# A change to a kernel

A Trainium2 kernel in raw Bass. Each change is traced through the code before it is run; then its result is given, and at the end why.

## The inputs

From the reference program:

~~~python
kernel_name = 'mk_conv_seq_d2_conv_nchw256_44d5bb'
~~~

The reference program's inputs, by name, type and shape:

~~~text
x: float32 [4, 256, 64, 64]
L0_conv_wq: float32 [32, 256]
L0_conv_bq: float32 [32]
L0_conv_wk: float32 [32, 256]
L0_conv_bk: float32 [32]
L0_conv_wv: float32 [256, 256]
L0_conv_bv: float32 [256]
L0_conv_gamma: float32 [1]
L1_conv_norm_g: float32 [256]
L1_conv_norm_b: float32 [256]
L1_conv_in_w: float32 [772, 256]
L1_conv_conv_w: float32 [512, 4]
L1_conv_conv_b: float32 [512]
L1_conv_dt_bias: float32 [4]
L1_conv_A_log: float32 [4]
L1_conv_Dp: float32 [4]
L1_conv_rms_w: float32 [256]
L1_conv_out_w: float32 [256, 256]
L1_conv_se1_w: float32 [64, 256]
L1_conv_se1_b: float32 [64]
L1_conv_se2_w: float32 [256, 64]
L1_conv_se2_b: float32 [256]
~~~

## The kernel

This version passes the check below. Parts that the changes do not touch are left out, as marked.

~~~python
from contextlib import ExitStack
import concourse.bass as bass
from concourse import mybir
ALU = mybir.AluOpType
ACT = mybir.ActivationFunctionType
AX = mybir.AxisListType
F32 = mybir.dt.float32
F16 = mybir.dt.float16
I32 = mybir.dt.int32
P = 128
B, C, N = 4, 256, 4096
CH = C // P
D = C // 8
BLK = 512
NB = N // BLK
QT = BLK // P
KT = N // P
KB = N // BLK
NST, HD, NH = 128, 64, 4
CONVD = C + 2 * NST
CM = CONVD // P
TAPS = 4
HALO = TAPS - 1
TH = QT * NH
RING = 4
P32S = 2
PSHIFT = 14 * 0.6931471805599453
MROW = 256.0
STK = 3 * D
VW = C + 2
EXPMASK = 0x7F800000
ONEBITS = 127 << 23
FILLS = ([("xT", 0)] * 2 + [("x1T", 0)] * 2 + [("uT", 0)] * 2 + [("dt", 1)] + [("xbc", 0)] * CM
         + [("z", 0)] * 2 + [("dAT", 1), ("cumT", 1)] + [("xsB", 0)] * QT
         + [("cb", 1), ("y", 1), ("st", 1)] * QT + [("yT", 0)] * 2 + [("out", 0)] * 2)
NF = len(FILLS)
FIRST = {}
for _n, (_name, _e) in enumerate(FILLS):
    FIRST.setdefault(_name, _n)
PER_EMPTIER = [sum(1 for _, e in FILLS if e == who) for who in (0, 1)]
AT_NORM, AT_X1T, AT_UT, AT_DT = 0, 1, 3, 4
AT_XBC, AT_Z, AT_DAT, AT_CUM = 5, 9, 10, 11
AT_XSB = 12
AT_CHUNK, CHUNK_STEPS = 13, 3
AT_RMS, AT_YT, AT_OUT = 27, 29, 30
NO_MAX, TWO_MAX = (0, 6, KT - 2, KT - 1), (15, 18, 21, 24)
MAX_TILES, _n = [], 0
for _k in range(KT):
    _m = 0 if _k in NO_MAX else 2 if _k in TWO_MAX else 1
    MAX_TILES.append(list(range(_n, _n + _m)))
    _n += _m
assert _n == KT
def fill_of(name, k=0):
    return FIRST[name] + (3 * k if name in ("cb", "y", "st") else k)
def emptied_count(f):
    return sum(1 for _, e in FILLS[:f + 1] if e == FILLS[f][1])
def conv_attention_mamba_kernel(nc, x, wqkT, bqk, wvT, wv, gamma, inT, wqk, conv_w, conv_b,
                                dt_bias, A_log, Dp, outT, se1T, se1_b, se2T, columns, out):
    ctx = ExitStack()
    with ctx:
        def sb(name, shape, dt=F32):
            return ctx.enter_context(nc.sbuf_tensor(name, shape, dt))
        def ps(name):
            return ctx.enter_context(nc.psum_tensor(name, [P, 512], F32))
        def sem(name):
            return ctx.enter_context(nc.semaphore(name))
        x_sb = sb("x_sb", [P, CH, N])
        img = sb("img", [P, CH, N])
        v_hi = sb("v_hi", [P, KT, VW], F16)
        v_lo = sb("v_lo", [P, KT, VW], F16)
        qk_hi = sb("qk_hi", [2 * D, BLK], F16)
        qk_lo = sb("qk_lo", [2 * D, BLK], F16)
        kstack = sb("kstack", [STK + 2, N], F16)
        q_next = sb("q_next", [STK + 2, BLK], F16)
        q_cur = sb("q_cur", [STK + 2, BLK], F16)
        wqkT_sb = sb("wqkT_sb", [P, CH, 2 * D])
        wvT_sb = sb("wvT_sb", [P, CH, C])
        inT_sb = sb("inT_sb", [P, CH, 2 * C + 2 * NST + NH])
        outT_sb = sb("outT_sb", [P, CH, C])
        se1T_sb = sb("se1T_sb", [P, CH, C // 4])
# ... lines 81 to 83 left out
        se1b = sb("se1b", [C // 4, 1])
        cw = sb("cw", [P, CM, TAPS])
        cb = sb("cb", [P, CM])
        bqk_sb = sb("bqk_sb", [2 * D, 1])
        gam = sb("gam", [P, 1])
# ... lines 89 to 92 left out
        dcol = sb("dcol", [P, NH])
        ident = sb("ident", [P, P])
        identh = sb("identh", [P, P], F16)
        zrow = sb("zrow", [TH, P])
        wnat = img[:, 0, 0:4 * C]
# ... lines 98 to 105 left out
        qkf = sb("qkf", [2 * D, BLK])
        p32 = sb("p32", [P, P32S, BLK])
        p_hi = sb("p_hi", [P, RING, BLK], F16)
        p_lo = sb("p_lo", [P, RING, BLK], F16)
        maxes = sb("maxes", [P, QT, KB])
        mcol = sb("mcol", [P, 2, QT])
# ... lines 112 to 123 left out
        nwi = nw[:, :, :].bitcast(I32)
        xbc = sb("xbc", [P, CM, HALO + BLK])
        acc_c = sb("acc_c", [P, CM, BLK])
        th = xp[:, 1]
        zh = sb("zh", [P, QT, C])
# ... lines 129 to 142 left out
        S = sb("S", [P, C])
# ... lines 144 to 156 left out
        rows_d = nc.dram_tensor("rows_d", (TH * P,), F32, kind="Internal").ap()
        hi_d = nc.dram_tensor("hi_d", (2 * D, N), F16, kind="Internal").ap()
        lo_d = nc.dram_tensor("lo_d", (2 * D, N), F16, kind="Internal").ap()
        tot_d = nc.dram_tensor("tot_d", (TH,), F32, kind="Internal").ap()
        w_loaded = sem("w_loaded")
        ident_ready = sem("ident_ready")
        consts_ready = sem("consts_ready")
        wmax_ready = sem("wmax_ready")
# ... lines 165 to 186 left out
        exp_done = sem("exp_done")
        hi_done = sem("hi_done")
        lo_done = sem("lo_done")
        pv_done = sem("pv_done")
        x1_done = sem("x1_done")
        xb_ready = sem("xb_ready")
# ... lines 193 to 233 left out
        settled = sem("settled")
        from_one = [ident_ready, consts_ready, wmax_ready, wmax_all, prep_done,
                    x_loaded, xmax_ready, xmax_all, scales_ready, xp_ready, qk_filled,
                    qk_emptied, v_filled, v_hi_done, v_lo_done, qk_stored, k_loaded,
                    q_loaded, mx_ready, max_done, m_ready, m_filled, q_next_done,
                    q_cur_ready, et_ready, exp_done, hi_done, lo_done, pv_done,
                    x1_done, xb_ready, filled, act_emptied, dve_emptied, u_ready,
                    halo_done, tap0_done, conv_done, tanh_done, silu_done, zt_done,
# ... lines 242 to 250 left out
        def n_emptied(g, f):
            return g * PER_EMPTIER[FILLS[f][1]] + emptied_count(f) + 1
        def n_filled(g, f):
            return g * NF + f + 2
        def bank(f):
            return pl[f % 2]
        def settle(e):
            e.sem_inc(settled, 1)
        @block.sync
        def _(e):
            def batch_start(b):
                e.wait_ge(final_done, b * CH * 2 + 1)
                settle(e)
                for h in range(CH):
                    e.dma_start(x_sb[:, h, :], xv[b, :, h, :]).then_inc(x_loaded, 16)
                with e.Fori(0, NB) as j:
                    e.wait_ge(qk_emptied, b * NB + j + 2)
                    settle(e)
                    for dst, src in ((hi_d, qk_hi), (lo_d, qk_lo)):
                        e.dma_start(dst[:, bass.ds(j * BLK, BLK)], src[:, :]).then_inc(qk_stored, 16)
                e.wait_ge(qk_stored, (b + 1) * NB * 32 + 1)
                e.wait_ge(et_ready, b * NB * KT + 1)
                settle(e)
                for src, row in ((hi_d, 0), (lo_d, D), (hi_d, 2 * D)):
                    e.dma_start(kstack[row:row + D, :], src[D:2 * D, :]).then_inc(k_loaded, 16)
            def load_q(g, i):
                e.wait_ge(q_cur_ready, g + 1)
                settle(e)
                for src, row in ((hi_d, 0), (hi_d, D), (lo_d, 2 * D)):
                    e.dma_start(q_next[row:row + D, :], src[0:D, bass.ds(i * BLK, BLK)])\
                        .then_inc(q_loaded, 16)
            def decay_rows(g):
                e.wait_ge(rows_ready, g + 2)
                e.dma_start(rows_d.rearrange("(r i) -> r i", i=P), dAr[:, :]).then_inc(rows_stored, 16)
                e.wait_ge(cum_ready, g + 2)
                e.dma_start(tot_d.rearrange("(r a) -> r a", a=1), cumr[:, P - 1:P]).then_inc(rows_stored, 16)
                e.wait_ge(rows_stored, (g + 1) * 32 + 1)
                e.wait_ge(filled, g * NF + fill_of("z", 1) + 2)
                settle(e)
                e.wait_ge(scan_done, g * QT + 1)
                e.wait_ge(Sd_ready, g * QT + 1)
                e.dma_start(dAb, rows_d.partition_broadcast(P)).then_inc(rows_loaded, 16)
                e.dma_start(totb[:, :], tot_d.partition_broadcast(P)).then_inc(rows_loaded, 16)
            with e.Fori(0, B) as b:
                batch_start(b)
                load_q(b * NB, 0)
                load_q(b * NB + 1, 1)
                with e.Fori(1, NB - 1) as i:
                    load_q(b * NB + i + 1, i + 1)
                    decay_rows(b * NB + i - 1)
                decay_rows(b * NB + NB - 2)
                decay_rows(b * NB + NB - 1)
                for n in range(CH * 2):
                    h, half = n // 2, n % 2
                    e.wait_ge(final_done, b * CH * 2 + n + 2)
                    settle(e)
                    e.dma_start(ov[b, :, h, half * (N // 2):(half + 1) * (N // 2)],
                                img[:, h, half * (N // 2):(half + 1) * (N // 2)]).then_inc(out_stored, 16)
            e.wait_ge(out_stored, B * CH * 2 * 16 + 1)
        @block.gpsimd
        def _(e):
            for semaphore in from_one:
                e.sem_inc(semaphore, 1)
            e.memset(ident[:, :], 0.0)
            e.memset(identh[:, :], 0.0)
            e.memset(v_hi[:, :, :], 1.0)
            e.memset(v_lo[:, :, :], 0.0)
            e.drain()
            e.memset(kstack[STK:STK + 2, :], -MROW)
            e.drain()
            e.memset(wnat, 0.0)
            e.memset(wmax[:, :], 0.0)
            e.drain()
            for m in (ident, identh):
                e.affine_select(out=m[:, :], in_=m[:, :], compare_op=ALU.not_equal, fill=1.0, base=0,
                                pattern=[[-1, P]], channel_multiplier=1)
            e.drain().then_inc(ident_ready, 1)
            wdmas = [(wqkT_sb[:, :, :], wqkT.rearrange("(h p) n -> p h n", p=P)),
                     (wvT_sb[:, :, :], wvT.rearrange("(h p) n -> p h n", p=P)),
                     (inT_sb[:, :, :], inT.rearrange("(h p) n -> p h n", p=P)),
                     (outT_sb[:, :, :], outT.rearrange("(h p) n -> p h n", p=P)),
                     (se1T_sb[:, :, :], se1T.rearrange("(h p) n -> p h n", p=P)),
                     (se2T_sb[:, :], se2T),
                     (cw[:, :, :], conv_w.rearrange("(m p) k -> p m k", p=P)),
                     (cb[:, :], conv_b),
                     (bqk_sb[:, :], bqk.rearrange("(p a) -> p a", a=1)),
                     (se1b[:, :], se1_b.rearrange("(p a) -> p a", a=1)),
                     (gam[:, :], gamma.partition_broadcast(P)),
                     (dtb[:, :], dt_bias.partition_broadcast(P)),
                     (alog[:, :], A_log.partition_broadcast(P)),
                     (dcol[:, :], Dp.partition_broadcast(P)),
                     (wnat[:, 0:2 * C].rearrange("p (h n) -> p h n", h=2), wv.rearrange("(h p) n -> p h n", p=P)),
                     (wnat[0:D, 2 * C:3 * C], wqk[0:D, :]),
                     (wnat[0:D, 3 * C:4 * C], wqk[D:2 * D, :]),
                     (wmax[0:D, 3:4], bqk[0:D].rearrange("(p a) -> p a", a=1)),
                     (wmax[0:D, 4:5], bqk[D:2 * D].rearrange("(p a) -> p a", a=1))]
            wdmas.append((cols[:, :, :], columns))
            for dst, src in wdmas:
                e.dma_start(dst, src).then_inc(w_loaded, 16)
            e.wait_ge(w_loaded, 16 * len(wdmas))
            e.drain().then_inc(consts_ready, 1)
            e.wait_ge(wmax_ready, 2)
            e.partition_all_reduce(wmaxa[:, :], wmax[:, :], P, bass.bass_isa.ReduceOp.absmax).then_inc(wmax_all, 1)
            def batch_start(b):
                e.wait_ge(xmax_ready, b + 2)
                settle(e)
                e.partition_all_reduce(xmaxa[:, :], xmax[:, :], P, bass.bass_isa.ReduceOp.max).then_inc(xmax_all, 1)
                e.wait_ge(filled, b * NB * NF + 1)
                settle(e)
                e.memset(S[:, :], 0.0).then_inc(state_zero, 1)
                with e.Fori(0, NB // 2) as jj:
                    for r in range(2):
                        j = jj * 2 + r
                        e.wait_ge(x_loaded, (b + 1) * CH * 16 + 1)
                        e.wait_ge(v_filled, b * NB * 2 + j * 2 - (2 if r else 0) + 1)
                        settle(e)
                        e.tensor_copy(xp[:, r, :, :], x_sb[:, :, bass.ds(j * BLK, BLK)]).then_inc(xp_ready, 1)
            def source_weights(g, c):
                e.wait_ge(scan_done, g * QT + max(c - 1, 0) + 1)
                e.tensor_tensor(idt[:, c % 2], ident[:, :].unsqueeze(1).to_broadcast([P, NH, P]),
                                dt16[:, c * NH:(c + 1) * NH].unsqueeze(2).to_broadcast([P, NH, P]),
                                ALU.mult).then_inc(idt_ready, 1)
            def skip_product(g, c):
                e.wait_ge(act_emptied, n_emptied(g, fill_of("xsB", c)))
                e.wait_ge(y1_ready, g * QT + c + 1)
                e.tensor_tensor(xd[:, :].rearrange("p (h d) -> p h d", h=NH),
                                xsB[:, c, 0:C].rearrange("p (h d) -> p h d", h=NH),
                                dcol[:, :].unsqueeze(2).to_broadcast([P, NH, HD]), ALU.mult).then_inc(xd_ready, 1)
            def layer1(g):
                for m in range(CM):
                    e.wait_ge(act_emptied, n_emptied(g, fill_of("xbc", m)))
                    e.wait_ge(filled, g * NF + 1)
                    settle(e)
                    e.tensor_scalar(acc_c[:, m, :], xbc[:, m, HALO:HALO + BLK], cw[:, m, HALO:TAPS], cb[:, m:m + 1],
                                    ALU.mult, ALU.add).then_inc(tap0_done, 1)
                e.wait_ge(dt_ready, g + 2)
                source_weights(g, 0)
                skip_product(g, 0)
                for c in range(QT):
                    e.wait_ge(lt_ready, g * QT + c + 2)
                    e.wait_ge(S_ready, g * QT + c + 1)
                    e.tensor_tensor(xw[:, :].rearrange("p (h d) -> p h d", h=NH),
                                    xsB[:, c, 0:C].rearrange("p (h d) -> p h d", h=NH),
                                    lt[:, :, P - 1:P].to_broadcast([P, NH, HD]), ALU.mult).then_inc(xw_ready, 1)
                    e.wait_ge(rows_loaded, (g + 1) * 32 + 1)
                    e.tensor_tensor(Sd[:, :].rearrange("p (h d) -> p h d", h=NH),
                                    S[:, :].rearrange("p (h d) -> p h d", h=NH),
                                    totb[:, c * NH:(c + 1) * NH].unsqueeze(2).to_broadcast([P, NH, HD]),
                                    ALU.mult).then_inc(Sd_ready, 1)
                    if c + 1 < QT:
                        source_weights(g, c + 1)
                    e.wait_ge(y1_ready, g * QT + c + 2)
                    e.wait_ge(zs_done, g + 2)
                    e.tensor_tensor(yt[:, 0, :], yt[:, 0, :], yt[:, 1, :], ALU.add)
                    e.drain()
                    e.tensor_tensor(y[:, c, :], yt[:, 0, :], zt[:, c, :], ALU.mult).then_inc(y_ready, 1)
                    if c + 1 < QT:
                        skip_product(g, c + 1)
            with e.Fori(0, B) as b:
                batch_start(b)
                with e.Fori(0, NB) as i:
                    layer1(b * NB + i)
        @block.scalar
        def _(e):
            e.wait_ge(wmax_ready, 2)
            e.activation(arow[:, :], alog[:, :], ACT.Exp).then_inc(prep_done, 1)
            def batch_start(b):
                e.wait_ge(scales_ready, b + 2)
                e.wait_ge(pv_done, b * NB * KT + RING + 1)
                settle(e)
                with e.Fori(0, NB) as j:
                    for t in range(2):
                        e.wait_ge(v_filled, b * NB * 2 + j * 2 + t + 2)
                        settle(e)
                        e.activation(v_hi[:, bass.ds(j * 4 + t * 2, 2), 0:C],
                                     pl[t][:, :].rearrange("p (n c) -> p n c", n=2), ACT.Copy,
                                     scale=sc[:, 0:1]).then_inc(v_hi_done, 1)
            def exp_tile(g, k):
                e.wait_ge(et_ready, g * KT + k + 2)
                e.wait_ge(lo_done, g * KT + k + 2)
                e.activation(p32[:, k % P32S, :], p_et[:, :], ACT.Exp).then_inc(exp_done, 1)
            def hi_tile(g, k):
                e.wait_ge(exp_done, g * KT + k + 2)
                e.wait_ge(pv_done, g * KT + k + 2)
                e.activation(p_hi[:, k % RING, :], p32[:, k % P32S, :], ACT.Copy).then_inc(hi_done, 1)
            def attention(g, i, more, behind):
                for k in range(KT):
                    if k + 1 < KT:
                        hi_tile(g, k + 1)
                    if k + 2 < KT:
                        exp_tile(g, k + 2)
                    if behind:
                        layer1(g - 1, i - 1, k)
                residual(g, i, more)
            def residual(g, i, more):
                e.wait_ge(filled, g * NF + 1)
                settle(e)
                for h in range(CH):
                    e.activation(xb[:, h, :], x_sb[:, h, bass.ds(i * BLK, BLK)], ACT.Identity,
                                 bias=gbv[:, h:h + 1]).then_inc(xb_ready, 1)
                if more:
                    exp_tile(g + 1, 0)
                    hi_tile(g + 1, 0)
                for k in range(2):
                    if more and k == 1:
                        exp_tile(g + 1, 1)
                    f = fill_of("xT", k)
                    e.wait_ge(filled, n_filled(g, f))
                    e.wait_ge(x1_done, (g + 1) * QT + 1)
                    e.activation(xT[:, 2 * k:2 * k + 2, :], bank(f)[:, :].rearrange("p (t c) -> p t c", t=2),
                                 ACT.Copy).then_inc(act_emptied, 1)
            def layer1(g, i, k):
                if AT_X1T <= k < AT_X1T + CH:
                    h = k - AT_X1T
# ... lines 465 to 474 left out
                if k == AT_DT:
                    e.wait_ge(dtabs_ready, g + 2)
                    e.activation(dtt[:, 2, :], dtt[:, 1, :], ACT.Exp, scale=-1.0).then_inc(dtexp_done, 1)
                if AT_XBC <= k < AT_XBC + CM:
                    m = k - AT_XBC
                    f = fill_of("xbc", m)
# ... lines 481 to 484 left out
                if k == AT_XBC + 3:
                    e.wait_ge(dt_ready, g + 2)
                    e.activation(dA16[:, :], dtt[:, 7, :], ACT.Exp).then_inc(dA_done, 1)
                if AT_XBC + 2 <= k < AT_XBC + 2 + CM:
                    m = k - AT_XBC - 2
                    e.wait_ge(conv_done, g * CM + m + 2)
                    e.wait_ge(silu_done, g * CM + max(m - 1, 0) + 1)
                    e.activation(th[:, m % 2, :], acc_c[:, m, :], ACT.Tanh).then_inc(tanh_done, 1)
                if AT_Z <= k < AT_Z + 2:
# ... lines 494 to 518 left out
                if k == AT_OUT:
                    for h in range(CH):
# ... lines 521 to 525 left out
                        e.activation(img[:, h, bass.ds(i * BLK, BLK)], bank(f)[:, :], ACT.Copy,
                                     accum_out=pool1[:, h:h + 1]).then_inc(act_emptied, 1)
            with e.Fori(0, B) as b:
                batch_start(b)
                def halo_count(g):
                    return g + b + 1
                def stored_count(g):
                    return b * CH * 2 * 16
                exp_tile(b * NB, 0)
                hi_tile(b * NB, 0)
                exp_tile(b * NB, 1)
                attention(b * NB, 0, True, False)
                with e.Fori(1, NB - 1) as i:
                    attention(b * NB + i, i, True, True)
                attention(b * NB + NB - 1, NB - 1, False, True)
                for k in range(KT):
                    layer1(b * NB + NB - 1, NB - 1, k)
                e.wait_ge(se1_filled, b + 2)
                e.activation(hdn[:, :], pl[0][0:C // 4, 0:1], ACT.Relu, bias=se1b[:, :]).then_inc(hdn_ready, 1)
# ... lines 545 to 550 left out
        def _(e):
            e.wait_ge(ident_ready, 2)
            e.wait_ge(consts_ready, 2)
            e.sem_inc(pv_done, RING)
            e.sem_inc(x1_done, QT)
            def projections(b):
# ... lines 557 to 559 left out
                settle(e)
                with e.Fori(0, NB // 2) as jj:
                    for r in range(2):
                        j = jj * 2 + r
# ... lines 564 to 577 left out
            def max_tile(g, n):
                e.wait_ge(max_done, g * KT + n + 1)
                if n == 0:
                    e.wait_ge(q_loaded, (g + 1) * 48 + 1)
                    e.wait_ge(q_next_done, g + 1)
                q, kb = n // KB, n % KB
                e.matmul(p_mx[:, :], q_next[0:STK, q * P:(q + 1) * P], kstack[0:STK, kb * BLK:(kb + 1) * BLK],
                         start=True, stop=True).then_inc(mx_ready, 1)
            def max_rows(g):
                e.wait_ge(m_ready, g + 2)
                for t in range(QT):
                    mm = e.matmul(p_mx[STK:STK + 2, t * P:(t + 1) * P], mparts[:, t, :], identh[:, :],
                                  start=True, stop=True)
                mm.then_inc(m_filled, 1)
            def energies(g, k):
                e.wait_ge(exp_done, g * KT + k + 1)
                e.matmul(p_et[:, :], kstack[:, k * P:(k + 1) * P], q_cur[:, :],
                         start=True, stop=True).then_inc(et_ready, 1)
            def values(g, k):
                e.wait_ge(hi_done, g * KT + k + 2)
                r = k % RING
                for t in range(QT):
# ... lines 600 to 603 left out
                    e.matmul(acc[t][:, 0:C], p_hi[:, r, t * P:(t + 1) * P], v_lo[:, k, 0:C],
                             start=False, stop=False, skip_group_check=True)
                e.wait_ge(lo_done, g * KT + k + 1 + P32S + 1)
                for t in range(QT):
                    mm = e.matmul(acc[t][:, 0:C + 1], p_lo[:, r, t * P:(t + 1) * P], v_hi[:, k, 0:C + 1],
                                  start=False, stop=(k == KT - 1))
                mm.then_inc(pv_done, 1)
            def attention(g, more, behind):
                for k in range(KT):
                    if k + 2 < KT:
                        energies(g, k + 2)
                    if more:
                        for n in MAX_TILES[k][:1]:
                            max_tile(g + 1, n)
                        if k == KT - 1:
                            max_rows(g + 1)
                    if behind:
                        layer1_early(g - 1, k)
                    values(g, k)
                    if more:
                        for n in MAX_TILES[k][1:]:
                            max_tile(g + 1, n)
                    if behind:
                        layer1(g - 1, k)
                if more:
                    first_energies(g + 1)
                residual(g, more)
            def first_energies(g):
                e.wait_ge(q_cur_ready, g + 2)
                energies(g, 0)
            def begin(g, f):
                if f >= 2:
                    e.wait_ge(dve_emptied if FILLS[f - 2][1] else act_emptied, n_emptied(g, f - 2))
                else:
                    e.wait_ge(act_emptied, g * PER_EMPTIER[0] + 1)
                return bank(f)
            def residual(g, more):
                for k in range(2):
                    if more and k == 1:
                        energies(g + 1, 1)
                    f = fill_of("xT", k)
                    o = begin(g, f)
                    e.wait_ge(xb_ready, (g + 1) * CH + 1)
                    for t in range(2):
                        for h in range(CH):
                            mm = e.transpose(o[:, t * C + h * P:t * C + (h + 1) * P],
                                             xb[:, h, (2 * k + t) * P:(2 * k + t + 1) * P], ident[:, :])
                    mm.then_inc(filled, 1)
            def turn(g, f, src, h):
                o = begin(g, f)
                for t in range(QT):
                    mm = e.transpose(o[:, t * P:(t + 1) * P], src[:, t, h * P:(h + 1) * P], ident[:, :])
                mm.then_inc(filled, 1)
            def layer1_early(g, k):
                for c in range(QT):
                    if k == AT_CHUNK + CHUNK_STEPS * c + 1:
                        f = fill_of("cb", c)
                        o = begin(g, f)
                        e.matmul(o[:, 0:P], xc[:, 2, c * P:(c + 1) * P], xc[:, 3, c * P:(c + 1) * P],
                                 start=True, stop=True).then_inc(filled, 1)
            def layer1(g, k):
                if AT_X1T <= k < AT_X1T + CH:
                    e.wait_ge(x1_done, (g + 2) * QT + 1)
# ... lines 667 to 671 left out
                if k == AT_DT:
# ... lines 673 to 679 left out
                    mm.then_inc(filled, 1)
                if AT_XBC <= k < AT_XBC + CM:
                    m = k - AT_XBC
                    f = fill_of("xbc", m)
# ... lines 684 to 697 left out
                if k == AT_DAT:
                    f = fill_of("dAT")
                    o = begin(g, f)
                    e.wait_ge(dA_done, g + 2)
                    e.transpose(o[0:TH, 0:P], dA16[:, :], ident[:, :]).then_inc(filled, 1)
                if k == AT_CUM:
                    f = fill_of("cumT")
                    o = begin(g, f)
                    e.wait_ge(cum_ready, g + 2)
                    settle(e)
                    e.transpose(o[:, 0:TH], cumr[:, :], ident[0:TH, 0:TH]).then_inc(filled, 1)
                if AT_XSB <= k < AT_XSB + 2:
                    for c in range(2 * (k - AT_XSB), 2 * (k - AT_XSB) + 2):
                        f = fill_of("xsB", c)
                        o = begin(g, f)
                        e.wait_ge(silu_done, (g + 1) * CM + 1)
                        for m in range(CM - 1):
                            mm = e.transpose(o[:, m * P:(m + 1) * P], xc[:, m, c * P:(c + 1) * P], ident[:, :])
                        mm.then_inc(filled, 1)
                for c in range(QT):
                    if k == AT_CHUNK + CHUNK_STEPS * c + 2:
# ... lines 719 to 722 left out
                        e.wait_ge(S_ready, g * QT + c + 1)
                        e.matmul(o[:, C:2 * C], xc[:, 3, c * P:(c + 1) * P], S[:, :], start=True, stop=True)
                        e.wait_ge(mt_ready, g * QT + c + 2)
                        for h in range(NH):
                            mm = e.matmul(o[:, h * HD:(h + 1) * HD], mt[:, h, :], xsB[:, c, h * HD:(h + 1) * HD],
                                          start=True, stop=True)
                        mm.then_inc(filled, 1)
                        f = fill_of("st", c)
                        o = begin(g, f)
                        e.wait_ge(xw_ready, g * QT + c + 2)
                        e.matmul(o[:, 0:C], xsB[:, c, C:C + NST], xw[:, :], start=True, stop=True).then_inc(filled, 1)
                if k == AT_YT:
                    e.wait_ge(yn_ready, g + 2)
                    for h in range(CH):
                        turn(g, fill_of("yT", h), x1, h)
                if k == AT_OUT:
                    e.wait_ge(act_emptied, n_emptied(g, fill_of("yT", 1)))
                    for m in range(CH):
# ... lines 741 to 745 left out
                        mm.then_inc(filled, 1)
            with e.Fori(0, B) as b:
                projections(b)
                e.wait_ge(k_loaded, (b + 1) * 48 + 1)
                for n in range(KT):
                    max_tile(b * NB, n)
                max_rows(b * NB)
                first_energies(b * NB)
                energies(b * NB, 1)
                def zero_count(g):
                    return b + 1
                attention(b * NB, True, False)
                with e.Fori(1, NB - 1) as i:
                    attention(b * NB + i, True, True)
                attention(b * NB + NB - 1, False, True)
                for k in range(KT):
                    layer1_early(b * NB + NB - 1, k)
                    layer1(b * NB + NB - 1, k)
                e.wait_ge(pooled_ready, b + 2)
                e.wait_ge(act_emptied, (b + 1) * NB * PER_EMPTIER[0] + 1)
                for h in range(CH):
                    mm = e.matmul(pl[0][0:C // 4, 0:1], se1T_sb[:, h, :], pools[:, h:h + 1],
                                  start=(h == 0), stop=(h == CH - 1))
                mm.then_inc(se1_filled, 1)
                e.wait_ge(hdn_ready, b + 2)
                for h in range(CH):
                    mm = e.matmul(pl[1][:, h:h + 1], se2T_sb[:, h * P:(h + 1) * P], hdn[:, :],
                                  start=True, stop=True)
                mm.then_inc(se2_filled, 1)
        @block.vector
        def _(e):
            v = nc.vector
            e.wait_ge(consts_ready, 2)
            v.tensor_reduce(wmax[:, 0:1], wnat[:, 0:2 * C], AX.X, ALU.max, apply_absolute_value=True)
            v.tensor_reduce(wmax[:, 1:2], wnat[:, 2 * C:3 * C], AX.X, ALU.max, apply_absolute_value=True)
            v.tensor_reduce(wmax[:, 2:3], wnat[:, 3 * C:4 * C], AX.X, ALU.max, apply_absolute_value=True)
            v.tensor_scalar(alog[:, :], alog[:, :], 80.0, None, ALU.min)
            v.tensor_scalar(gbv[:, :], bvcol, gam[:, 0:1], None, ALU.mult)
            v.tensor_scalar(cw[:, :, :], cw[:, :, :], 0.5, None, ALU.mult)
            v.tensor_scalar(cb[:, :], cb[:, :], 0.5, None, ALU.mult)
            e.drain().then_inc(wmax_ready, 1)
            e.wait_ge(prep_done, 2)
            v.tensor_scalar(arow[:, :], arow[:, :], -1.0, None, ALU.mult)
            e.wait_ge(wmax_all, 2)
            e.drain()
            e.sem_inc(lo_done, P32S)
            def scales(b):
                for h in range(CH):
                    e.wait_ge(x_loaded, (b + 1) * CH * 16 + 1)
                    v.tensor_reduce(xmax[:, h:h + 1], x_sb[:, h, :], AX.X, ALU.max, apply_absolute_value=True)
                e.drain().then_inc(xmax_ready, 1)
                e.wait_ge(xmax_all, b + 2)
                v.tensor_reduce(sc[:, 1:2], xmaxa[:, :], AX.X, ALU.max)
                e.drain()
                v.tensor_scalar(sc[:, 1:2], sc[:, 1:2], float(C), None, ALU.mult)
                e.drain()
                v.tensor_scalar(sc[:, 2:5], wmaxa[:, 0:3], sc[:, 1:2], 1e-30, ALU.mult, ALU.max)
                e.drain()
                v.tensor_tensor(sc[:, 3:5], sc[:, 3:5], wmaxa[:, 3:5], ALU.add)
                e.drain()
                v.tensor_scalar(sci[:, 2:5], sc[:, 2:5].bitcast(I32), EXPMASK, None, ALU.bitwise_and)
                e.drain()
                v.tensor_scalar(sc[:, 0:1].bitcast(I32), sci[:, 2:3], -1.0, float((2 * 127 + 14) << 23),
                                ALU.mult, ALU.add)
                v.tensor_tensor(sci[:, 5:6], sci[:, 4:5], sci[:, 3:4], ALU.subtract)
                e.drain()
                v.tensor_scalar(sci[:, 6:7], sci[:, 5:6], 0.5, float(ONEBITS), ALU.mult, ALU.add)
# ... lines 813 to 822 left out
            def split_projections(b):
                e.wait_ge(k_loaded, b * 48 + 1)
                e.wait_ge(q_loaded, b * NB * 48 + 1)
                e.wait_ge(pv_done, b * NB * KT + RING + 1)
                settle(e)
                with e.Fori(0, NB) as j:
                    e.wait_ge(qk_filled, b * NB + j + 2)
                    v.tensor_scalar(qkf[:, :], p_et[0:2 * D, :], bqk_sb[:, :], qkscale[:, :], ALU.add, ALU.mult)
# ... lines 831 to 834 left out
                    v.tensor_tensor(qk_lo[:, :], qkf[:, :], qk_hi[:, :],
                                    ALU.subtract).then_inc(qk_emptied, 1)
                    for t in range(2):
                        e.wait_ge(v_hi_done, b * NB * 2 + j * 2 + t + 2)
                        settle(e)
                        v.scalar_tensor_tensor(v_lo[:, bass.ds(j * 4 + t * 2, 2), 0:C],
                                               pl[t][:, :].rearrange("p (n c) -> p n c", n=2), sc[:, 0:1],
                                               v_hi[:, bass.ds(j * 4 + t * 2, 2), 0:C],
                                               ALU.mult, ALU.subtract).then_inc(v_lo_done, 1)
            def max_tile(g, n):
                e.wait_ge(mx_ready, g * KT + n + 2)
                v.tensor_reduce(maxes[:, n // KB, n % KB:n % KB + 1], p_mx[:, :], AX.X, ALU.max)\
                    .then_inc(max_done, 1)
            def max_parts(g):
                e.drain()
                v.tensor_reduce(mcol[:, 0, :], maxes[:, :, :], AX.X, ALU.max)
                e.drain()
                v.tensor_scalar(mcol[:, 1, :], mcol[:, 0, :], -PSHIFT, 1.0 / MROW, ALU.add, ALU.mult)
                e.drain()
                v.tensor_copy(mparts[:, :, 0], mcol[:, 1, :])
                e.drain()
                v.tensor_tensor(mparts[:, :, 1], mcol[:, 1, :], mparts[:, :, 0], ALU.subtract)\
                    .then_inc(m_ready, 1)
            def next_queries(g):
                e.wait_ge(m_filled, g + 2)
                v.tensor_copy(q_next[STK:STK + 2, :], p_mx[STK:STK + 2, :]).then_inc(q_next_done, 1)
                e.wait_ge(et_ready, g * KT + 1)
                e.wait_ge(q_next_done, g + 2)
                v.tensor_copy(q_cur[:, :], q_next[:, :]).then_inc(q_cur_ready, 1)
            def lo_tile(g, k):
                e.wait_ge(hi_done, g * KT + k + 2)
                e.wait_ge(pv_done, g * KT + k + 2)
                v.tensor_tensor(p_lo[:, k % RING, :], p32[:, k % P32S, :], p_hi[:, k % RING, :],
                                ALU.subtract).then_inc(lo_done, 1)
            def attention(g, more, behind):
                lo_tile(g, 0)
                if behind:
                    output0(g - 1)
                for k in range(KT):
                    if more:
                        for n in MAX_TILES[k][:1]:
                            max_tile(g + 1, n)
                        if k == KT - 1:
                            next_queries(g + 1)
                    if k + 1 < KT:
                        lo_tile(g, k + 1)
                    if more:
                        for n in MAX_TILES[k][1:]:
                            max_tile(g + 1, n)
                        if k == KT - 3:
                            max_parts(g + 1)
                    if behind:
                        layer1(g - 1, k)
            def rsqrt_guess(src, scale, eps):
                v.tensor_scalar(nw[:, 0, :], src, scale, eps, ALU.mult, ALU.add)
                e.drain()
                v.tensor_scalar(nwi[:, 1, :], nwi[:, 0, :], 1, None, ALU.logical_shift_right)
                v.tensor_scalar(nw[:, 2, :], nw[:, 0, :], -0.5, None, ALU.mult)
                e.drain()
                v.tensor_scalar(nwi[:, 3, :], nwi[:, 1, :], -1.0, float(0x5F3759DF), ALU.mult, ALU.add)
            def newton(steps):
                for _ in range(steps):
                    e.drain()
                    v.tensor_tensor(nw[:, 0, :], nw[:, 3, :], nw[:, 3, :], ALU.mult)
                    e.drain()
                    v.tensor_tensor(nw[:, 1, :], nw[:, 0, :], nw[:, 2, :], ALU.mult)
                    e.drain()
                    v.scalar_tensor_tensor(nw[:, 3, :], nw[:, 1, :], 1.5, nw[:, 3, :], ALU.add, ALU.mult)
                e.drain()
            def output0(g):
                e.wait_ge(pv_done, (g + 1) * KT + RING + 1)
                e.wait_ge(act_emptied, n_emptied(g, fill_of("xT", 1)))
                for t in range(QT):
                    v.reciprocal(rden[:, 0, t:t + 1], acc[t][:, C:C + 1])
                e.drain()
                v.tensor_scalar(rden[:, 1, :], rden[:, 0, :], sc[:, 7:8], None, ALU.mult)
                e.drain()
                for t in range(QT):
                    v.scalar_tensor_tensor(x1[:, t, :], acc[t][:, 0:C], rden[:, 1, t:t + 1], xT[:, t, :],
                                           ALU.mult, ALU.add).then_inc(x1_done, 1)
            def layer1(g, k):
                if k == AT_NORM:
                    e.drain()
# ... lines 918 to 926 left out
                if k == AT_NORM + 2:
                    newton(1)
                    for t in range(QT):
                        ins = v.tensor_scalar(u[:, t, :], x1[:, t, :], mv[:, t, 0:1], nw[:, 3, t:t + 1],
                                              ALU.subtract, ALU.mult)
                    ins.then_inc(u_ready, 1)
                if k == AT_DT:
# ... lines 934 to 958 left out
                if k == AT_XBC + 2:
# ... lines 960 to 963 left out
                    v.tensor_tensor(dtt[:, 7, :].rearrange("p (t h) -> p t h", h=NH),
                                    dt16[:, :].rearrange("p (t h) -> p t h", h=NH),
                                    arow[:, :].unsqueeze(1).to_broadcast([P, QT, NH]), ALU.mult).then_inc(dt_ready, 1)
                if AT_XBC + 1 <= k < AT_XBC + 1 + CM:
                    m = k - AT_XBC - 1
                    e.wait_ge(tap0_done, g * CM + m + 2)
                    for j in range(HALO - 1, -1, -1):
                        ins = v.scalar_tensor_tensor(acc_c[:, m, :], xbc[:, m, j:j + BLK], cw[:, m, j:j + 1],
# ... lines 972 to 974 left out
                    ins.then_inc(conv_done, 1)
                if k == AT_XBC + CM:
                    e.drain()
                    v.tensor_copy(xbc[:, :, 0:HALO], xbc[:, :, BLK:BLK + HALO]).then_inc(halo_done, 1)
# ... lines 979 to 988 left out
                if k == AT_CUM:
                    f = fill_of("cumT")
                    e.wait_ge(filled, n_filled(g, f))
                    v.tensor_copy(cum16[:, :], bank(f)[:, 0:TH]).then_inc(dve_emptied, 1)
                if AT_XBC + 3 <= k < AT_XBC + 3 + CM:
                    m = k - AT_XBC - 3
                    e.wait_ge(tanh_done, g * CM + m + 2)
                    v.scalar_tensor_tensor(xc[:, m, :], th[:, m % 2, :], 1.0, acc_c[:, m, :], ALU.add, ALU.mult)\
                        .then_inc(silu_done, 1)
# ... lines 998 to 1046 left out
            e.drain()
            with e.Fori(0, B) as b:
                scales(b)
                v.memset(pools[:, :], 0.0)
# ... lines 1051 to 1072 left out
def kernel(**inputs):
# ... lines 1074 to 1094 left out
    for name, v in arrs.items():
        v = _np.ascontiguousarray(v)
        arrays[f"in_{name}_dram"] = v
        args.append(nc.dram_tensor(f"in_{name}_dram", v.shape, _mybir.dt.from_np(v.dtype), kind="ExternalInput").ap())
    shape = arrs["x"].shape
    args.append(nc.dram_tensor("out_0_dram", shape, _mybir.dt.float32, kind="ExternalOutput").ap())
# ... lines 1101 to 1104 left out
~~~

## The check

Each version is built for the chip and then run in the instruction-level simulator with its race detector on. The run must end, and the outputs must be finite and agree with the reference within bounds. A version can fail by a data race, a semaphore race, a deadlock, NaN or inf, wrong values, a read of memory that it has not written, or a refusal by the build. The simulator fills memory that was never written with NaN and refuses most reads of bytes that still belong to an earlier tile.

## Change 1, to the kernel above

~~~diff
--- before.py
+++ after.py
@@ -43,13 +43,14 @@
 AT_XSB = 12
 AT_CHUNK, CHUNK_STEPS = 13, 3
 AT_RMS, AT_YT, AT_OUT = 27, 29, 30
-NO_MAX, TWO_MAX = (0, 6, KT - 2, KT - 1), (15, 18, 21, 24)
+NO_MAX, TWO_MAX = (0, 6, KT - 2, KT - 1), (3, 4, 26, 29)
 MAX_TILES, _n = [], 0
 for _k in range(KT):
     _m = 0 if _k in NO_MAX else 2 if _k in TWO_MAX else 1
     MAX_TILES.append(list(range(_n, _n + _m)))
     _n += _m
 assert _n == KT
+POOL_LOW = range(7, 13)
 def fill_of(name, k=0):
     return FIRST[name] + (3 * k if name in ("cb", "y", "st") else k)
 def emptied_count(f):
@@ -311,20 +312,9 @@
         def _(e):
             for semaphore in from_one:
                 e.sem_inc(semaphore, 1)
-            e.memset(ident[:, :], 0.0)
-            e.memset(identh[:, :], 0.0)
-            e.memset(v_hi[:, :, :], 1.0)
-            e.memset(v_lo[:, :, :], 0.0)
-            e.drain()
-            e.memset(kstack[STK:STK + 2, :], -MROW)
-            e.drain()
             e.memset(wnat, 0.0)
             e.memset(wmax[:, :], 0.0)
             e.drain()
-            for m in (ident, identh):
-                e.affine_select(out=m[:, :], in_=m[:, :], compare_op=ALU.not_equal, fill=1.0, base=0,
-                                pattern=[[-1, P]], channel_multiplier=1)
-            e.drain().then_inc(ident_ready, 1)
             wdmas = [(wqkT_sb[:, :, :], wqkT.rearrange("(h p) n -> p h n", p=P)),
                      (wvT_sb[:, :, :], wvT.rearrange("(h p) n -> p h n", p=P)),
                      (inT_sb[:, :, :], inT.rearrange("(h p) n -> p h n", p=P)),
@@ -347,6 +337,15 @@
             wdmas.append((cols[:, :, :], columns))
             for dst, src in wdmas:
                 e.dma_start(dst, src).then_inc(w_loaded, 16)
+            e.memset(ident[:, :], 0.0)
+            e.memset(identh[:, :], 0.0)
+            e.drain()
+            e.memset(kstack[STK:STK + 2, :], -MROW)
+            e.drain()
+            for m in (ident, identh):
+                e.affine_select(out=m[:, :], in_=m[:, :], compare_op=ALU.not_equal, fill=1.0, base=0,
+                                pattern=[[-1, P]], channel_multiplier=1)
+            e.drain().then_inc(ident_ready, 1)
             e.wait_ge(w_loaded, 16 * len(wdmas))
             e.drain().then_inc(consts_ready, 1)
             e.wait_ge(wmax_ready, 2)
@@ -376,13 +375,24 @@
                 e.tensor_tensor(xd[:, :].rearrange("p (h d) -> p h d", h=NH),
                                 xsB[:, c, 0:C].rearrange("p (h d) -> p h d", h=NH),
                                 dcol[:, :].unsqueeze(2).to_broadcast([P, NH, HD]), ALU.mult).then_inc(xd_ready, 1)
-            def layer1(g):
+            def lo_tile(g, k):
+                e.wait_ge(hi_done, g * KT + k + 2)
+                e.wait_ge(pv_done, g * KT + k + 2)
+                e.wait_ge(lo_done, g * KT + k + P32S + 1)
+                e.tensor_tensor(p_lo[:, k % RING, :], p32[:, k % P32S, :], p_hi[:, k % RING, :],
+                                ALU.subtract).then_inc(lo_done, 1)
+            def layer1(g, more):
                 for m in range(CM):
+                    if more and m:
+                        lo_tile(g + 1, POOL_LOW[m - 1])
                     e.wait_ge(act_emptied, n_emptied(g, fill_of("xbc", m)))
                     e.wait_ge(filled, g * NF + 1)
                     settle(e)
                     e.tensor_scalar(acc_c[:, m, :], xbc[:, m, HALO:HALO + BLK], cw[:, m, HALO:TAPS], cb[:, m:m + 1],
                                     ALU.mult, ALU.add).then_inc(tap0_done, 1)
+                if more:
+                    for k in POOL_LOW[CM - 1:]:
+                        lo_tile(g + 1, k)
                 e.wait_ge(dt_ready, g + 2)
                 source_weights(g, 0)
                 skip_product(g, 0)
@@ -408,8 +418,9 @@
                         skip_product(g, c + 1)
             with e.Fori(0, B) as b:
                 batch_start(b)
-                with e.Fori(0, NB) as i:
-                    layer1(b * NB + i)
+                with e.Fori(0, NB - 1) as i:
+                    layer1(b * NB + i, True)
+                layer1(b * NB + NB - 1, False)
         @block.scalar
         def _(e):
             e.wait_ge(wmax_ready, 2)
@@ -775,6 +786,8 @@
         @block.vector
         def _(e):
             v = nc.vector
+            v.memset(v_hi[:, :, :], 1.0)
+            v.memset(v_lo[:, :, :], 0.0)
             e.wait_ge(consts_ready, 2)
             v.tensor_reduce(wmax[:, 0:1], wnat[:, 0:2 * C], AX.X, ALU.max, apply_absolute_value=True)
             v.tensor_reduce(wmax[:, 1:2], wnat[:, 2 * C:3 * C], AX.X, ALU.max, apply_absolute_value=True)
@@ -861,13 +874,17 @@
                 e.wait_ge(et_ready, g * KT + 1)
                 e.wait_ge(q_next_done, g + 2)
                 v.tensor_copy(q_cur[:, :], q_next[:, :]).then_inc(q_cur_ready, 1)
-            def lo_tile(g, k):
+            def lo_tile(g, k, behind):
+                if behind and k in POOL_LOW:
+                    return
                 e.wait_ge(hi_done, g * KT + k + 2)
                 e.wait_ge(pv_done, g * KT + k + 2)
+                if behind and k - 1 in POOL_LOW:
+                    e.wait_ge(lo_done, g * KT + k + P32S + 1)
                 v.tensor_tensor(p_lo[:, k % RING, :], p32[:, k % P32S, :], p_hi[:, k % RING, :],
                                 ALU.subtract).then_inc(lo_done, 1)
             def attention(g, more, behind):
-                lo_tile(g, 0)
+                lo_tile(g, 0, behind)
                 if behind:
                     output0(g - 1)
                 for k in range(KT):
@@ -877,7 +894,7 @@
                         if k == KT - 1:
                             next_queries(g + 1)
                     if k + 1 < KT:
-                        lo_tile(g, k + 1)
+                        lo_tile(g, k + 1, behind)
                     if more:
                         for n in MAX_TILES[k][1:]:
                             max_tile(g + 1, n)
~~~

### Trace

1. The diff, hunk by hunk.
- H1: `TWO_MAX` becomes (3, 4, 26, 29); changes `MAX_TILES` on TensorE and VectorE (`p_mx`, `maxes`, `mx_ready`, `max_done`). New `POOL_LOW = range(7, 13)`.
- H2: GpSimd loses the early memsets of `ident`, `identh`, `v_hi`, `v_lo`, `kstack` and the `affine_select`s.
- H3: all but the `v_hi`/`v_lo` memsets return after the `wdmas` issue, with `ident_ready`.
- H4: GpSimd `lo_tile` (writes `p_lo`, reads `p32`, `p_hi`, increments `lo_done`), called in `layer1` for tiles 7..12 of block g+1.
- H5: GpSimd loop split into NB-1 trips with `more=True`, one with `False`.
- H6: `v_hi`, `v_lo` memsets at the top of VectorE.
- H7, H8: VectorE skips tiles 7..12 when `behind`, waits on `lo_done` before tile 13.

2. H1. The total is 32 − 4 + 4 = 32, so the assert holds. Tiles: k=1:0, 2:1, 3:2,3, 4:4,5, 5:6, 7:7, then one each to 25:25, 26:26,27, 27:28, 28:29, 29:30,31. `max_parts` runs at k = KT−3 = 29 after `MAX_TILES[k][1:]`, so tile 31 is reduced before `maxes` is read. Both engines walk the same list, and TensorE's second tile follows `values(g, k)`, which needs lo tile k, issued by VectorE at step k−1. No cycle arises there.

3. H2, H3. `wnat`/`wmax` memsets still precede a drain and the DMAs. `ident`, `identh`, `kstack` rows 96..97 are targets of no DMA in `wdmas`. TensorE waits `ident_ready, 2` first; GpSimd's own `ident` read follows the drains. Any VectorE reader sits behind `consts_ready`, which GpSimd raises after the `ident_ready` drain.

4. H6, write after write on `v_hi`. ScalarE writes `v_hi` after `scales_ready, b + 2`, incremented in lines of `scales` that are left out. The printed path has VectorE's `e.drain().then_inc(wmax_ready, 1)` after the memsets, and ScalarE opens with `wait_ge(wmax_ready, 2)`. That orders it. TensorE's read of the ones column `v_hi[:, k, C]` follows `hi_done` from ScalarE. `v_lo` is rewritten on VectorE after several drains. The memsets touch no semaphore, so running before the `from_one` increments is harmless.

5. `lo_done` counts. Start 1, plus `sem_inc(lo_done, P32S)` = 3. After tiles 0..k−1 of block g: g·32+k+3, exactly the new wait `g * KT + k + P32S + 1`. Producers: block b·8 is all VectorE (`behind` false, seen from the TensorE and ScalarE loops; VectorE's main loop is left out). Blocks b·8+1..b·8+7 get tiles 7..12 from GpSimd `layer1(g, True)`, g = b·8..b·8+6. `POOL_LOW[m-1]` for m=1..3 gives 7, 8, 9; `POOL_LOW[3:]` gives 10, 11, 12. Each block still totals 32 increments.

6. Can two increments meet one wait? Block 1: GpSimd tile 7 waits 42, reached only by VectorE tile 6. Tile 8 waits 43, from tile 7, up to tile 12 waiting 47. VectorE tile 13 (k−1=12 in `POOL_LOW`) waits 48, from tile 12. Block 7, tile 13: 224+16 = 240, same shape. Every increment waits for the previous one's value, so the chain is total and each value has one producer. Block 1's tile 7 also follows the initial `sem_inc` through tile 6.

7. Buffers of the moved tile. Reads `p32` slot k%2 and `p_hi` slot k%4 after `hi_done, g*KT+k+2`; writes `p_lo` slot k%4 after `pv_done, g*KT+k+2`. `pv_done` starts at 1+4 = 5, so tile 7 of block 1 needs 41, meaning values of tile 3 (slot 3) have finished. ScalarE `exp_tile(k)` waits `lo_done` g·32+k+2, tile k−2 done, freeing its slot. `values` waits g·32+k+4, tile k done. Operands are all SBUF, mixed fp32/fp16 on 128 partitions; the Trainium skill, "GPSIMD Engine Reference", forbids only PSUM here and states the elementwise path computes in fp32. No other GpSimd instruction writes these buffers, so the inter-core warning of that page does not apply.

8. Deadlock, first half. Let G = g+1 be the attention block. GpSimd order: tap0(0), lo7, tap0(1), lo8, tap0(2), lo9, tap0(3), lo10, lo11, lo12, `dt_ready`.
- tap0(m) needs ScalarE emptying xbc m at step 5+m, filled by TensorE `layer1` step 5+m after `values(G, 5+m)`, needing lo 5+m.
- m=0: lo5 (VectorE step 4). lo7 needs hi7 (ScalarE step 6 start) and lo6 (VectorE step 5, before its `layer1`). ScalarE step 5: hi6, exp7 (lo5), empty xbc0. Free.
- tap0(1): `values(6)` needs lo6; ScalarE step 6: exp8 needs lo6. Free.
- lo8: hi8 at step 7 start. tap0(2): ScalarE step 7 exp9 needs lo7, `values(7)` lo7, both earlier in the queue. Within step 7 the xbc emptying is printed before tanh(0).
- lo9: hi9 at ScalarE step 8, after step 7's tanh(0), needing conv 0 (VectorE step 6, tap0(0)). Done. VectorE step 6 has no max tile.
- tap0(3): ScalarE step 8 exp10 needs lo8, `values(8)` lo8. TensorE step 8 max tile 8 needs VectorE step 7's tile 7, after conv 0. Free.

9. Deadlock, second half. lo10 needs hi10, after ScalarE step 8: `dt_ready` (VectorE step 7) and tanh(1) (conv 1, VectorE step 7, tap0(1)). Done. lo11: ScalarE step 9: exp11 (lo9), tanh(2) needs conv 2 (step 8, tap0(2)) and silu 0 (VectorE step 8, after tanh 0); z emptying after `values(9)`. lo12: ScalarE step 10: exp12 (lo10), tanh(3) needs conv 3 (step 9, tap0(3)) and silu 1; z after `values(10)`; `pv_done` needs values 8. All depend only on earlier queue entries. The waits of the z steps and of VectorE step 10 are partly left out.

10. Work delayed behind lo12: `source_weights(g, 0)` and `skip_product(g, 0)`. Their consumers belong to chunk steps 13 and later, and `skip_product` already waited on xsB at step 12. VectorE tile 13 at step 12 waits for lo12, which step 9 showed needs nothing past VectorE step 10's max tile. Going backward, GpSimd `layer1(g−1)` ends on `y1_ready`, `zs_done` of the previous attention block, as before.

11. Batch edge. `layer1(b*NB+7, False)` issues no lo tiles, and block (b+1)·8 stays on VectorE, so GpSimd `batch_start` is not asked for tiles it cannot supply. No allocation changes.

12. Weighing. No certain fault was found. The riskiest new access is GpSimd's write of `p_lo` with its `lo_done` increment; it is closed by `wait_ge(pv_done, g*KT+k+2)` and `wait_ge(lo_done, g*KT+k+P32S+1)`, mirrored on VectorE's tile 13. Residual possibilities, in order: a cycle through left-out waits in steps 7..12, a semaphore-race report on the shared `lo_done`. The forecast is a pass.

Verdict before the run: it passes the check (chance of passing: 76 in 100).

### Result

The version passed the check.

## Why change 1 passed

A near version failed with a data race:

~~~text
RaceCondition: Serialization hazard (Pool instruction with Q7 core 6 writing SBUF partitions 96-111 then Pool instruction with Q7 core 0 writing SBUF partitions 96-111): the earlier instruction is Pool instruction #28 and engine Pool is only synchronized with Pool instructions through #6 when the current instruction issues; two Q7 cores both reading, or both writing, the same 16 SBUF partitions at the same time can corrupt data and hang the Pool engine (seen on trn2 hardware). Make the Pool engine wait for the earlier instruction's completion before it issues the current one.
Earlier instruction:
I-363 :  PL Memset out=[dt.float16@identh_set:[[128, 128], [1, 128]]] mode=Const constant=0 
[cut]
~~~

From that version to this one:

~~~diff
--- before.py
+++ after.py
@@ -340,4 +340,5 @@
             e.memset(ident[:, :], 0.0)
             e.memset(identh[:, :], 0.0)
+            e.drain()
             e.memset(kstack[STK:STK + 2, :], -MROW)
             e.drain()
~~~

The tightest place is the reordered GpSimd prologue, which now reads `e.memset(identh[:, :], 0.0)`, `e.drain()`, `e.memset(kstack[STK:STK + 2, :], -MROW)`. With `STK = 3 * D` = 96, the `kstack` memset starts at partition 96. The message counts Q7 cores from the operand's start partition, so core 0 writes partitions 96-111. The `identh` memset starts at 0, so core 6 writes those same partitions. The rule comes from the message: two Q7 cores writing the same 16 partitions at once can corrupt data and hang Pool, even on different tensors. The Trainium skill, "GPSIMD Engine Reference", gives the ground: consecutive Pool instructions are no barrier between cores.

The near version lacks that drain. Its message names I-363, the `identh` memset, as the earlier instruction; the later one is cut, but the `kstack` memset is the only Pool instruction between that memset and the next drain, and it starts at partition 96. The original kernel had the drain after `e.memset(v_lo[:, :, :], 0.0)`, and the change keeps one in the new position.

The other risk is `lo_done` shared by two engines. `e.wait_ge(lo_done, g * KT + k + P32S + 1)` on each GpSimd tile and on VectorE's tile 13 chains the increments (block 1: 42 for tile 7, 48 for tile 13). A version without that wait: not run. A chip run: not run.

The trace in hindsight. Steps 5 to 9 decided the forecast: one producer per `lo_done` value and no cycle through GpSimd's queue. One sentence of step 6 is false as written: not every increment waits for the previous one's value. Only GpSimd's tiles 7 to 12 and VectorE's tile 13 carry that wait, and VectorE's other tiles follow one another in queue order with no wait on `lo_done`.

The trace missed the risk that the near version exposes. Step 3 checked the `kstack` memset only against the `wdmas` targets and the readers. It did not check it against the preceding `identh` memset on partitions 96-111, and never named the drain between them.

Steps 4, 5, 8, 9 and 10 rested partly on left-out lines (`scales`, VectorE's main loop, the xbc and z steps of `layer1`). The pass settles step 12's two doubts for the simulator: no cycle, and no semaphore race on `lo_done`.

To carry over. When GpSimd instructions are moved or regrouped, compare the start partition of each with its neighbours on that queue. Where a write starting at partition 96 follows a write starting at 0 that covers those partitions, check that a drain or completion wait still stands between them, even on different tensors.
